# A change to a kernel

A Trainium2 kernel in raw Bass. Each change is traced through the code before it is run; then its result is given, and at the end why.

## The inputs

From the reference program:

~~~python
kernel_name = 'mk_sandwich_d1_jaxref_r8_2fe901'
~~~

The reference program's inputs, by name, type and shape:

~~~text
L0_attn_x: float32 [1, 2048, 128]
L0_attn_Wq: float32 [128, 128]
L0_attn_Wk: float32 [128, 128]
L0_attn_Wv: float32 [128, 128]
L0_attn_gq: float32 [8]
L0_attn_gk: float32 [8]
L0_attn_Wo: float32 [128, 128]
L0_attn_bo: float32 [128]
L0_attn_ln_w: float32 [128]
L0_attn_ln_b: float32 [128]
L0_ffn_ln_gamma: float32 [128]
L0_ffn_ln_beta: float32 [128]
L0_ffn_router_w: float32 [128, 8]
L0_ffn_gate_up_w: float32 [8, 128, 1024]
L0_ffn_down_w: float32 [8, 512, 128]
L0_ffn_shared_gate_up_w: float32 [128, 256]
L0_ffn_shared_down_w: float32 [128, 128]
~~~

## The kernel

This version passes the check below. Parts that the changes do not touch are left out, as marked.

~~~python
from contextlib import ExitStack
import concourse.bass as bass
from concourse import mybir
P = 128
T = 2048
D = 128
H = 16
HD = D // H
SLOTS = 4
G = 4
NG = H // G
TB = 512
SUB = TB // P
NB = T // TB
ST = T // P
E = 8
F = 512
FC = F // P
NQKV = 3 * D + H
NT = 15
NU = NT + 1
WE = 2 * F + FC * D
GS, DS = 3, 5
ROUNDS = NG * ST
LAG = 3
# ... lines 26 to 35 left out
ACT = mybir.ActivationFunctionType
AX_X = mybir.AxisListType.X
LOW_SLOT, HIGH_AGAIN, LOW_AGAIN = (1, 2), (2, 1), (3, 3)
C_ID, C_MA, C_MB, C_IO = 0, P, 2 * P, 3 * P
C_FULL, C_UPTO, C_TILE = C_IO + E, C_IO + E + SUB, C_IO + E + SUB + E * E
V_LNW, V_LNB, V_GAM, V_BET, V_GQ, V_GK, V_BO = 0, 1, 2, 3, 4, 5, 5 + HD
V_GROW, V_BROW = V_BO + D, V_BO + 2 * D
NCONST, NVEC = C_TILE + NT, 5 + HD + 3 * D
K_IDENT, K_UNDER, K_ONES = 0, P, 2 * P
# ... lines 45 to 54 stand in the diff
MAX_ROUND, BOUND_ROUND, SCALE_ROUND, SPLIT_ROUND = 17, 26, 29, 33
PROLOGUE = [("tokens", 0), ("project", 0), ("square", 0), ("tokens", 1), ("project", 1), ("high", 0),
            ("square", 1), ("turn", 0), ("tokens", 2), ("rounds", 1), ("high", 1), ("project", 2),
            ("square", 2), ("turn", 1), ("tokens", 3), ("rounds", 1), ("high", 2), ("project", 3), ("rounds", 1),
            ("square", 3), ("turn", 2), ("rounds", 2), ("high", 3), ("rounds", 3), ("turn", 3)]
WIDE_FROM = 9
def score_pair(n):
    return (n - 2 * WIDE_FROM) % 3 if n >= 2 * WIDE_FROM else n % 2
def scores_before(n):
    return max([m + 1 for m in range(max(n - 40, 0), n) if score_pair(m) == score_pair(n)], default=0)
PARTS = [(u, part) for u in range(1, NU) for part in (0, 1, 2)] + [(u, 1) for u in range(NU, NU + LAG)]
CARRIED_PARTS = PARTS[LAST_PART + 1 - FIRST_PART:]
def parts_in(i, k):
    parts = [(i - 1, *CARRIED_PARTS[n])
             for n, at in enumerate(CARRIED) if at == k and i > 1]
    parts += [(i, 0, part) for part, at in SHARED_PARTS.items() if at == k]
# ... lines 71 to 73 left out
def build(nc, x, wqkv, vecs, consts, ident16, wo, router, gu, down, out):
    ctx = ExitStack()
    with ctx:
        def sb(name, shape, dt=F32):
            return ctx.enter_context(nc.sbuf_tensor(name, shape, dt))
        def sem(name):
            return ctx.enter_context(nc.semaphore(name))
# ... lines 81 to 85 left out
        hid_hi = sb("hid_hi", [P, LAG, TB], F16)
        hid_lo = sb("hid_lo", [P, LAG, TB], F16)
        vg = sb("vg", [P, ST, H, HD])
        qT = sb("qT", [P, NG, TB], F16)
        coll = sb("coll", [P, NG, TB])
# ... lines 91 to 102 left out
        gu_ring = sb("gu_ring", [P, GS, 4 * F], F16)
        dn_ring = sb("dn_ring", [P, DS, 2 * FC * D], F16)
# ... lines 105 to 139 left out
        over = sb("over", [P, NT, E])
        tilef = sb("tilef", [P, NT])
        tile_e = sb("tile_e", [P, 2, NT], I32)
# ... lines 143 to 150 left out
        y_out = work[:, 14 * TB:14 * TB + NT * D].rearrange("p (n d) -> p n d", d=D)
        xg = work[:, 18 * TB:18 * TB + NT * D].bitcast(F16).rearrange("p (n d) -> p n d", d=2 * D)
# ... lines 153 to 160 left out
        gu_more = [kT_rows[:, n * 4 * F:(n + 1) * 4 * F] for n in range(4)] + [res_rows[:, n * 4 * F:(n + 1) * 4 * F] for n in (2, 3)]
        dn_more = [vg_rows[:, n * 2 * FC * D:(n + 1) * 2 * FC * D] for n in range(4)]
        NQK = 2 * SUB * H
        with ExitStack() as pro_ctx:
            def scratch(name, shape, dt=F32):
                return pro_ctx.enter_context(nc.sbuf_tensor(name, shape, dt))
# ... lines 167 to 177 left out
        raw = [m.rearrange("p (s n) -> p s n", s=SUB)
               for m in (pwork[:, TB:TB + SUB * NQKV], coll[:].rearrange("p g t -> p (g t)")[:, 0:SUB * NQKV])]
# ... lines 180 to 188 left out
        xs_dram = nc.dram_tensor("xs_dram", (NT * P, 2 * D), F16).ap()
        ys_dram = [nc.dram_tensor(f"ys_dram{n}", (NT * P, D), F32).ap() for n in (0, 1)]
        S = ctx.enter_context(nc.psum_tensor("S", [P, G, TB], F32))
        AV = ctx.enter_context(nc.psum_tensor("AV", [P, TB], F32))
        GB = ctx.enter_context(nc.psum_tensor("GB", [P, TB], F32))
        UO = ctx.enter_context(nc.psum_tensor("UO", [P, 2, TB], F32))
        UB, OB = UO[:, 0, :], UO[:, 1, :]
# ... lines 196 to 214 left out
        weights_saved = [sem(f"weights_saved{n}") for n in range(GS)]
        mask_ready = sem("mask_ready")
        rank_mm = sem("rank_mm")
        slot_ready = sem("slot_ready")
        tile_ready = sem("tile_ready")
        row_ready = sem("row_ready")
        scattered = sem("scattered")
        tiles_in = [sem(f"tiles_in{n}") for n in range(3)]
        tile_mm = sem("tile_mm")
        tile_turned = sem("tile_turned")
        gu_loaded = [sem(f"gu_loaded{n}") for n in range(GS)]
        dn_loaded = [sem(f"dn_loaded{n}") for n in range(DS)]
        gu_extra = [sem(f"gu_extra{n}") for n in range(len(gu_more))]
        dn_extra = [sem(f"dn_extra{n}") for n in range(len(dn_more))]
        y_ready = sem("y_ready")
        y_saved = sem("y_saved")
        y_gathered = [sem(f"y_gathered{n}") for n in (0, 1)]
        setup = sem("setup")
        pro = sem("pro")
        h_ready = sem("h_ready")
        hT_mm = sem("hT_mm")
        hT_ready = sem("hT_ready")
        qkv_mm = sem("qkv_mm")
        raw_ready = sem("raw_ready")
        sq_ready = sem("sq_ready")
        unit_ready = sem("unit_ready")
        hi_ready = sem("hi_ready")
        lo_ready = sem("lo_ready")
# ... lines 243 to 256 left out
        proj_read = sem("proj_read")
        place_ready = sem("place_ready")
# ... lines 259 to 265 left out
        up_mm = sem("up_mm")
        gate_clipped = sem("gate_clipped")
        prod_ready = sem("prod_ready")
        sg_ready = sem("sg_ready")
        hid_ready = sem("hid_ready")
        hid_high = sem("hid_high")
        hid_split = sem("hid_split")
        down_mm = sem("down_mm")
        out_ready = sem("out_ready")
# ... lines 275 to 310 stand in the diff
            return min(u + 2, NT)
        def tile_group(t):
            return 0 if t < 2 else 1 if t < 8 else 2
        def scale(n):
            return scl[:, n:n + 1]
        def score_banks(i, k, half):
            pair = score_pair(2 * (i * ROUNDS + k) + half)
            return UO[:] if pair == 2 else S[:, 2 * pair:2 * pair + 2, :]
        def turned_bank(b, n):
            dst = (q_out if b else qT[:]) if n < 2 else kT[:, :, b * TB:(b + 1) * TB]
            return dst[:, 2 * (n % 2):2 * (n % 2) + 2, :], (UB, OB)[n % 2].bitcast(F16).rearrange("p (g t) -> p g t", g=2)
        def rsqrt(link, v, y, t, halves=(0, 1)):
# ... lines 323 to 346 left out
        def wait(eng, s, value):
            if not isinstance(value, int) or value > 0:
                eng.wait_ge(s, value)
        block = ctx.enter_context(nc.Block())
        @block.sync
        def _(sp):
# ... lines 353 to 361 left out
            sp.dma_start(xs_dram.rearrange("(n p) d -> p n d", p=P),
                         gu_ring[:].rearrange("p n d -> p (n d)")[:, 0:NT * 2 * D].rearrange("p (n d) -> p n d", d=2 * D)).then_inc(xs_cleared, 16)
# ... lines 364 to 369 left out
                sp.dma_start(qT[:, g, :], q_dram[i + 1, :, g, :]).then_inc(q_staged[g], 16)
            def residual(i):
                wait(sp, out_ready, i - 2)
                sp.dma_start(x1[i % 2], x[:, (i - 1) * SUB:i * SUB, :]).then_inc(in_x1, 16)
            def save_weights(e):
                sp.wait_ge(weights_split, e + 1)
                sp.dma_start(gu_dram[e], gu_ring[:, e % GS, :]).then_inc(weights_saved[e % GS], 16)
                sp.dma_start(dn_dram[e], dn_ring[:, e % GS, :]).then_inc(weights_saved[e % GS], 16)
            def load_weights(i, t):
# ... lines 379 to 388 stand in the diff
                t0, t1 = ((0, 2), (2, 8), (8, NT))[n]
                if n == 0:
                    sp.wait_ge(scattered, i * 2 * SUB * 16)
                    wait(sp, tile_mm, (i - 1) * NT)
                sp.dma_start(xg[:, t0:t1, :], xs_dram[t0 * P:t1 * P, :].rearrange("(n p) d -> p n d", p=P)).then_inc(tiles_in[n], 16)
            def save_y(i, t):
# ... lines 395 to 401 stand in the diff
            def experts(i, attention):
# ... lines 403 to 418 stand in the diff
                for t in range(3):
                    load_weights(i, t)
                    if i > 1:
                        save_y(i - 1, NT - 5 + t)
                if i > 1:
                    save_y(i - 1, NT - 2)
                load_tiles(i, 0)
                if i > 1:
                    save_y(i - 1, NT - 1)
                load_tiles(i, 1)
                load_tiles(i, 2)
                for t in range(3, NT):
                    while attention and (staged + 1) * ST < FIRST_PART + 3 * (t - 3) + 2:
                        stage(i, staged)
                        staged += 1
# ... lines 434 to 442 stand in the diff
            stage(0, 0)
            sp.wait_ge(bound_ready, 1)
            sp.dma_start(bound_dram.rearrange("(p n) -> p n", n=3), bound[:]).then_inc(bound_saved, 16)
            sp.wait_ge(bound_saved, 16)
            sp.dma_start(bounds[:], bound_dram.partition_broadcast(P)).then_inc(in_bounds, 16)
            stage(0, 1)
            for e in range(E):
                save_weights(e)
            stage(0, 2)
# ... lines 452 to 454 left out
            for n in range(GS):
                sp.wait_ge(weights_saved[n], len(range(n, E, GS)) * 32)
# ... lines 457 to 460 left out
            save_result(NB - 1)
            save_result(NB)
# ... lines 463 to 466 left out
        def _(pool):
            nc.gpsimd.memset(gu_ring[:].rearrange("p n d -> p (n d)")[:, 0:NT * 2 * D], 0.0).then_inc(cleared, 1)
# ... lines 469 to 474 left out
            def scatter(i, pairs):
                if pairs[0] == 0:
                    pool.wait_ge(slot_ready, i)
                    pool.wait_ge(row_ready, i * 2)
                    if i == 1:
                        pool.wait_ge(xs_cleared, 16)
                    for n in range(3):
                        wait(pool, tiles_in[n], (i - 1) * 16)
                for n in pairs:
                    nc.gpsimd.indirect_dma_start(
                        xs_dram, bass.IndirectOffsetOnAxis(ap=slot[:, i % 2, n:n + 1], axis=0),
                        xrow[:, n % SUB, :], None).then_inc(scattered, 16)
            def gather(i, pairs):
                if pairs[0] == 0:
                    pool.wait_ge(y_saved, i * NT * 16)
                    if i == 1:
                        pool.wait_ge(q_saved, NB * 16)
                    if not late(i):
                        wait(pool, out_ready, i - 1)
                for n in pairs:
                    nc.gpsimd.indirect_dma_start(
                        (y_last if late(i) else y_tok)[:, n // SUB, n % SUB, :], None, ys_dram[i % 2],
                        bass.IndirectOffsetOnAxis(ap=slot[:, i % 2, n:n + 1], axis=0)).then_inc(y_gathered[i % 2], 16)
            def product(i, u):
                n = (i - 1) * NU + u
                pool.wait_ge(prod_ready, n + 1)
                pool.wait_ge(sg_ready, n + 1)
# ... lines 502 to 504 left out
            for i in range(1, NB + 1):
                if i == 1:
                    scatter(i, range(8))
                elif late(i):
                    scatter(i, range(8))
                    product(i - 1, NU - 2)
                    product(i - 1, NU - 1)
                else:
                    scatter(i, (0, 1, 2, 3))
                    product(i - 1, NU - 2)
                    scatter(i, (4, 5, 6, 7))
# ... lines 516 to 523 stand in the diff
        @block.scalar
        def _(act):
            for dst, src in ((const_sb, consts), (vec_sb, vecs), (id16, ident16)):
                act.dma_start(dst[:], src).then_inc(in_const, 16)
            act.wait_ge(setup, 1)
            nc.scalar.activation(twt[:, 0, 0, 0:1], sig_bias[:], ACT.Sigmoid).then_inc(act_warm, 1)
            def transposed(b):
                act.wait_ge(hT_mm, b + 1)
                wait(act, qkv_mm, b * SUB)
                nc.scalar.activation(hT, UB, ACT.Copy).then_inc(hT_ready, 1)
            def project(b):
                if b >= 2:
                    act.wait_ge(lo_ready, 2 * b - 2)
                for j in range(SUB):
                    act.wait_ge(qkv_mm, b * SUB + j + 1)
                    nc.scalar.activation(raw[b % 2][:, j, :], (GB, OB)[j % 2][:, 0:NQKV], ACT.Copy).then_inc(raw_ready, 1)
# ... lines 540 to 553 left out
            def silu(i, c):
                n = (i - 1) * NU + c
                act.wait_ge(gate_clipped, n + 1)
                if n >= 2:
                    act.wait_ge(hid_ready, n - 1)
                nc.scalar.activation(sg[c % 2], gate_c[c % 2], ACT.Sigmoid, scale=scale(S_SIG)).then_inc(sg_ready, 1)
            def tile_copied(i, t):
                act.wait_ge(tile_mm, (i - 1) * NT + t + 1)
                act.wait_ge(up_mm, (i - 1) * NU + t - 1 if t >= 3 else (i - 2) * NU + t + NT - 1)
                nc.scalar.activation(xT[:, t % 3, :], tile_bank(i, t), ACT.Copy).then_inc(tile_turned, 1)
            def hidden_high(i, c):
                n = (i - 1) * NU + c
                act.wait_ge(hid_ready, n + 1)
                if n >= LAG:
                    act.wait_ge(down_mm, n - LAG + 1)
                nc.scalar.activation(hid_hi[:, n % LAG], hid[c % 2], ACT.Copy).then_inc(hid_high, 1)
            def top_weights(i):
                act.wait_ge(diff_ready, i)
                nc.scalar.activation(twt[:, i % 2, 0, :], tdiff[:], ACT.Sigmoid, scale=-1.0).then_inc(twt_ready, 1)
                nc.scalar.activation(twt[:, i % 2, 1, :], tdiff[:], ACT.Sigmoid).then_inc(twt_ready, 1)
            def sigmoids(i, k):
                for half in (0, 1):
                    act.wait_ge(score_mm, i * 2 * ROUNDS + 2 * k + half + 1)
                    nc.scalar.activation(
                        res[:, k % 2, 2 * half:2 * half + 2, :].rearrange("p h t -> p (h t)"),
                        score_banks(i, k, half).rearrange("p h t -> p (h t)"), ACT.Sigmoid,
                        bias=-SHARP * THRESH, scale=SHARP / (QK_SCALE * QK_SCALE)).then_inc(sig_done, 1)
            def rounds(i, experts, first=0):
                for k in range(first, ROUNDS):
                    sigmoids(i, k)
                    if experts:
                        if k == ROUTE_ROUND:
                            top_weights(i)
                        for j, u, part in parts_in(i, k):
                            if part == 0:
# ... lines 589 to 603 left out
            for u, part in CARRIED_PARTS:
                if part == 0:
                    silu(NB - 1, u)
            for u in range(NU + 1):
                if u < NU:
                    silu(NB, u)
                if u == 0:
                    hidden_high(NB - 1, NU - 2)
                    hidden_high(NB - 1, NU - 1)
# ... lines 613 to 617 left out
        def _(pe):
            pe.wait_ge(in_qkv, 16)
            pe.wait_ge(in_const, 3 * 16)
            def turn_hidden(b, turned):
                pe.wait_ge(h_ready, b * SUB + SUB)
                wait(pe, qk_copied, 4 * turned)
                wait(pe, hT_ready, b)
                for j in range(SUB):
                    mm = nc.tensor.transpose(UB[:, j * P:(j + 1) * P], tok[:, j, :], ident)
                mm.then_inc(hT_mm, 1)
            def project_qkv(b, turned):
# ... lines 629 to 631 left out
                wait(pe, qk_copied, 4 * turned)
                for j in range(SUB):
                    wait(pe, raw_ready, max(b * SUB + j - 1, 0))
                    bank, h, n = (GB, OB)[j % 2], hT[:, j * P:(j + 1) * P], 2 * D + H
# ... lines 636 to 638 left out
            def turn_qk(b, projected, tokens):
# ... lines 640 to 642 left out
                for n in range(4):
# ... lines 644 to 647 left out
                    bank = (UB, OB)[n % 2][:].bitcast(F16)
                    for gg in (0, 1):
                        for j in range(SUB):
                            first = j * H + (2 * (n % 2) + gg) * G
                            mm = nc.tensor.transpose(
                                bank[:, gg * TB + j * P:gg * TB + (j + 1) * P],
                                split[:, n // 2, first:first + G, :, :].rearrange("p n s d -> p (n s d)"), id16[:, K_IDENT:K_IDENT + P])
                    mm.then_inc(qk_tr, 1)
            def scores(i, k):
# ... lines 657 to 659 left out
                elif s == 0:
                    pe.wait_ge(q_staged[g], i * 16)
                for j in range(G):
                    if j % 2 == 0:
                        wait(pe, sig_done, scores_before(2 * (i * ROUNDS + k) + j // 2))
# ... lines 665 to 671 left out
            def values(i, k):
                g, s = k // ST, k % ST
                if s == 0:
                    wait(pe, coll_ready, i * NG + g)
                if i == 0:
                    pe.wait_ge(vg_ready, s // SUB + 1)
                for j in range(G):
                    if j % 2 == 0:
                        pe.wait_ge(sig_done, i * 2 * ROUNDS + 2 * k + j // 2 + 1)
                    mm = nc.tensor.matmul(AV[32 * j:32 * j + HD, :], vg[:, s, G * g + j, :], res[:, k % 2, j, :],
                                          start=s == 0, stop=s == ST - 1)
                mm.then_inc(av_mm, 1)
            def gate_rows(i, g, readers):
                free(readers)
                if i == 0 and g == 0:
                    pe.wait_ge(setup, 7)
                nc.tensor.matmul(GB[:], gm_a[:], qT[:, g, :], start=True, stop=False)
                nc.tensor.matmul(GB[:], gm_b[:], qT[:, g, :], start=False, stop=True).then_inc(gateb_mm, 1)
            def project_first(i, g, readers):
                if g == 0:
                    free(readers)
# ... lines 693 to 695 left out
                for j in range(SUB):
                    nc.tensor.matmul(GB[:, j * D:(j + 1) * D], coll[:, g, j * P:(j + 1) * P], wo_sb[:, g, :],
                                     start=g == 0 and j == 0, stop=False)
            def project_last(i):
                pe.wait_ge(coll_ready, i * NG)
                for j in range(SUB):
                    mm = nc.tensor.matmul(GB[:, j * D:(j + 1) * D], coll[:, NG - 1, j * P:(j + 1) * P], wo_sb[:, NG - 1, :],
                                          start=False, stop=j == SUB - 1)
                mm.then_inc(proj_mm, 1)
            def turn_tokens(i):
                pe.wait_ge(n2_ready, i)
                for j in range(SUB):
                    mm = nc.tensor.transpose(GB[:, j * P:(j + 1) * P], tok[:, j, :], ident)
                mm.then_inc(n2_mm, 1)
            def route(i):
                pe.wait_ge(xn_ready, i * 3 - 2)
                for j in range(SUB):
                    mm = nc.tensor.matmul(GB[:, j * E:(j + 1) * E], xnT[:, j * P:(j + 1) * P], rws[:], start=True, stop=True)
                mm.then_inc(router_mm, 1)
            def free(readers):
                for s, value in readers:
                    wait(pe, s, value)
            def rank(i, readers):
                free(readers)
                pe.wait_ge(mask_ready, i)
                under, ones = id16[:, K_UNDER:K_UNDER + P], id16[:, K_ONES:K_ONES + P]
                for j in range(SUB):
                    for m in range(j + 1):
                        nc.tensor.matmul(GB[:, j * E:(j + 1) * E], under if m == j else ones, mask[:, m, :], start=m == 0, stop=m == j)
                for m in range(SUB):
                    mm = nc.tensor.matmul(GB[:, SUB * E:(SUB + 1) * E], ones, mask[:, m, :], start=m == 0, stop=m == SUB - 1)
                mm.then_inc(rank_mm, 1)
            def turn_tile(i, t):
                pe.wait_ge(tiles_in[tile_group(t)], i * 16)
                if t >= 2 and late(i):
                    pe.wait_ge(tile_turned, (i - 1) * NT + t - 1)
# ... lines 732 to 734 left out
            def three_passes(bank, w_hi, w_lo, v_hi, v_lo, first=True, last=True):
                for n, (w, v) in enumerate(((w_hi, v_hi), (w_hi, v_lo), (w_lo, v_hi))):
                    mm = nc.tensor.matmul(bank, w, v, start=first and n == 0, stop=last and n == 2)
# ... lines 738 to 748 left out
            def gate(i, u, readers):
                n, m = (i - 1) * NU + u, (i - 1) * NT + u - 1
                free(readers)
                if u == 0:
                    pe.wait_ge(xn_ready, i * 3)
                    pe.wait_ge(weights_split, E + 1)
                else:
                    pe.wait_ge(tile_turned, m + 1)
                    pe.wait_ge(*gu_place(i, u - 1)[1:])
                expand(gate_bank(i, u), u, i, 0).then_inc(gate_mm, 1)
                return [(gate_clipped, n + 1)]
            def up(i, u, readers):
                n, m = (i - 1) * NU + u, (i - 1) * NT + u - 1
                free(readers)
                expand(up_bank(i, u), u, i, 1).then_inc(up_mm, 1)
                return [(prod_ready, n + 1)]
            def shared_out(i, readers):
                n = (i - 1) * NU
                free(readers)
                pe.wait_ge(hid_split, n + 1)
                for j in range(SUB):
                    t = slice(j * P, (j + 1) * P)
                    mm = three_passes(shared_bank(i)[:, j * D:(j + 1) * D], hid_hi[:, n % LAG, t], hid_lo[:, n % LAG, t],
                                      dn_shared[:, 0:D], dn_shared[:, D:2 * D])
                mm.then_inc(down_mm, 1)
                return [(y_ready, n + 1)]
            def hidden_out(i, u, readers):
                n, m = (i - 1) * NU + u, (i - 1) * NT + u - 1
                free(readers)
                pe.wait_ge(hid_split, n + 1)
                pe.wait_ge(*dn_place(i, u - 1)[1:])
                w = dn_place(i, u - 1)[0].rearrange("p (h c d) -> p h c d", h=2, c=FC)
                for c in range(FC):
                    t = slice(c * P, (c + 1) * P)
                    mm = three_passes(y_bank(i, u), hid_hi[:, n % LAG, t], hid_lo[:, n % LAG, t], w[:, 0, c, :], w[:, 1, c, :],
                                      c == 0, c == FC - 1)
                mm.then_inc(down_mm, 1)
                return [(y_ready, n + 1)]
            def turn_tiles(i, u, readers):
                free(readers)
                for t in turned_with(u):
                    turn_tile(i, t)
                return [(tile_turned, (i - 1) * NT + turned_until(u))]
            def unit_part(i, u, part, readers):
                if part == 0:
                    return gate(i, u, readers)
                if part == 2:
                    return up(i, u, readers)
                read = []
                if u > LAG:
                    read += hidden_out(i, u - LAG, readers)
                if turned_with(u):
                    read += turn_tiles(i, u, [] if u > LAG else readers)
                return read
            def rounds(i, experts, first=0):
                readers = [(gateb_copied, i * NG)] if experts else [(qk_copied, 4 * NB)]
                for k in range(first, ROUNDS):
                    parts = parts_in(i, k)
                    scores(i, k)
                    if experts:
                        if k == OUT_ROUND:
                            project_last(i)
                            readers = [(proj_read, i)]
                        if k == TURN_ROUND:
                            free(readers)
                            turn_tokens(i)
                        if k == ROUTE_ROUND:
                            route(i)
                            readers = [(diff_ready, i)]
                        if k == RANK_ROUND:
                            rank(i, readers)
                            readers = [(place_ready, i)]
                    for j, u, part in parts[:1]:
                        readers = unit_part(j, u, part, readers)
                    if PROJECT_ROUND <= k < PROJECT_ROUND + NG - 1:
                        project_first(i, k - PROJECT_ROUND, readers)
                    if k > 0:
                        values(i, k - 1)
                    elif i > 0:
                        values(i - 1, ROUNDS - 1)
                    if (i, LAG, 1) in parts:
                        readers = shared_out(i, readers)
                    for j, u, part in parts[1:]:
                        readers = unit_part(j, u, part, readers)
                    if k in GATE_ROUNDS:
                        g = GATE_ROUNDS.index(k)
                        gate_rows(i, g, readers)
                        readers = [(gateb_copied, i * NG + g + 1)]
            def late_out(i, u):
                n = (i - 1) * NU + u
                if u == 0:
                    shared_out(i, [(prod_ready, n + LAG)])
                else:
                    hidden_out(i, u, [(y_ready, n - 1)])
            done, tokens, projected, turned = 0, 0, 0, 0
            for what, b in PROLOGUE:
# ... lines 845 to 847 left out
                elif what == "project":
                    project_qkv(b, turned)
                    projected += 1
                elif what == "turn":
                    turn_qk(b, projected, tokens)
                    turned += 1
                elif what == "rounds":
                    for k in range(done, done + b):
                        scores(0, k)
                        if k > 0:
                            values(0, k - 1)
                    done += b
            rounds(0, False, done)
            for i in range(1, NB):
# ... lines 862 to 880 stand in the diff
                    late_out(NB, u - LAG)
                turn_tiles(NB, u, [])
                if u > 0:
                    up(NB, u, [(prod_ready, n - 1)] + ([(y_ready, (NB - 1) * NU + 1)] if u == LAG + 1 else []))
            for u in range(NU - LAG, NU):
                late_out(NB, u)
        @block.vector
        def _(dve):
            v = nc.vector
            v.memset(sig_bias[:], -SHARP * THRESH).then_inc(setup, 1)
            v.memset(AV[:], 0.0).then_inc(setup, 1)
            v.memset(pause[:], 0.0).then_inc(out_saved, 16)
            s_var, s_t, s_fac = (small[:, n, :] for n in range(3))
            def stats(link, src, first=0, count=SUB):
# ... lines 895 to 900 left out
                aggregate(link, first, count)
            def aggregate(link, first=0, count=SUB):
                for j in range(count):
                    ins = v.bn_aggr(mv[:, first + j, :], bst[:, j, :])
# ... lines 905 to 922 left out
            def tokens(b):
                wait(dve, hT_mm, b)
# ... lines 925 to 985 left out
            def collapse(i, g):
                dve.wait_ge(av_mm, i * ROUNDS + (g + 1) * ST)
                dve.wait_ge(gateb_copied, i * NG + g + 1)
                if g == 0:
                    wait(dve, proj_mm, i)
                v.tensor_tensor(coll[:, g, :], AV[:], gate_q[:], ALU.mult).then_inc(coll_ready, 1)
            def attention_out(i, link):
                dve.wait_ge(proj_mm, i)
                sums = []
                for j in range(SUB + 1):
                    if j < SUB:
                        link.count(v.tensor_tensor(tok[:, j, :], GB[:, j * D:(j + 1) * D], vec_sb[:, V_BO:V_BO + D], ALU.add))
# ... lines 998 to 1002 left out
                dve.memset(pause[:], 0.0).then_inc(proj_read, 1)
# ... lines 1004 to 1015 left out
                if i > 1:
                    unit_part(i - 1, *CARRIED_PARTS[0])
# ... lines 1018 to 1025 left out
            def expert_in(i):
                dve.wait_ge(n2_mm, i)
                v.tensor_scalar(xnT, GB[:], scale(S_GAM), scale(S_BET), ALU.mult, ALU.add).then_inc(xn_ready, 1)
# ... lines 1029 to 1037 left out
            def rows_split(i):
                wait(dve, scattered, (i - 1) * 2 * SUB * 16)
# ... lines 1040 to 1042 left out
            def choose(i, link):
                dve.wait_ge(router_mm, i)
                link(v.tensor_copy(logit[:], GB[:, 0:SUB * E].rearrange("p (s e) -> p s e", s=SUB)), alone=True)
# ... lines 1046 to 1063 left out
            def places(i, link):
                dve.wait_ge(rank_mm, i)
                k4 = const_sb[:, C_FULL:C_FULL + SUB]
                under = const_sb[:, C_UPTO:C_UPTO + E * E].rearrange("p (a b) -> p a b", a=E)
                link(v.tensor_tensor(full[:], GB[:, SUB * E:(SUB + 1) * E].unsqueeze(2).to_broadcast([P, E, SUB]),
                                     k4.unsqueeze(1).to_broadcast([P, E, SUB]), ALU.is_gt))
                link(v.tensor_reduce(tiles[:], full[:], AX_X, ALU.add))
                link(v.tensor_tensor(upto[:], tiles[:].unsqueeze(1).to_broadcast([P, E, E]), under, ALU.mult))
                link(v.tensor_reduce(ends[:], upto[:], AX_X, ALU.add))
                link(v.tensor_tensor(starts[:], ends[:], tiles[:], ALU.subtract))
                v.scalar_tensor_tensor(out=place[:], in0=starts[:].unsqueeze(1).to_broadcast([P, SUB, E]), scalar=float(P),
                                       in1=GB[:, 0:SUB * E].rearrange("p (s e) -> p s e", s=SUB), op0=ALU.mult, op1=ALU.add).then_inc(place_ready, 1)
                dve.wait_ge(place_ready, i)
                link(v.tensor_tensor(picked[:], hot[:], place[:].unsqueeze(1).to_broadcast([P, 2, SUB, E]), ALU.mult))
                link(v.tensor_reduce(slotf[:], picked[:].rearrange("p n s e -> p (n s) e"), AX_X, ALU.add))
                v.tensor_copy(slot[:, i % 2, :], slotf[:]).then_inc(slot_ready, 1)
                link(v.tensor_tensor(over[:], const_sb[:, C_TILE:C_TILE + NT].unsqueeze(2).to_broadcast([P, NT, E]),
                                     ends[:].unsqueeze(1).to_broadcast([P, NT, E]), ALU.is_ge))
                link(v.tensor_reduce(tilef[:], over[:], AX_X, ALU.add))
                v.tensor_scalar(tile_e[:, i % 2, :], tilef[:], float(E - 1), None, ALU.min).then_inc(tile_ready, 1)
            def hidden(i, u, part):
                n = (i - 1) * NU + u
                if part == 0:
# ... lines 1087 to 1089 left out
                    v.tensor_scalar(gate_c[u % 2], gate_bank(i, u), scale(S_HI), scale(S_LO), ALU.min, ALU.max).then_inc(gate_clipped, 1)
                else:
                    dve.wait_ge(up_mm, n + 1)
                    dve.wait_ge(gate_clipped, n + 1)
                    if n >= 2:
                        dve.wait_ge(hid_ready, n - 1)
                    v.scalar_tensor_tensor(out=prod[u % 2], in0=gate_c[u % 2], scalar=scale(S_PROD), in1=up_bank(i, u),
                                           op0=ALU.mult, op1=ALU.mult).then_inc(prod_ready, 1)
            def hidden_low(i, u):
                n = (i - 1) * NU + u
                if not high_by_act(i, u):
                    dve.wait_ge(hid_ready, n + 1)
                    if n >= LAG:
                        dve.wait_ge(down_mm, n - LAG + 1)
                    v.tensor_copy(hid_hi[:, n % LAG], hid[u % 2]).then_inc(hid_high, 1)
                dve.wait_ge(hid_high, n + 1)
                v.tensor_tensor(hid_lo[:, n % LAG], hid[u % 2], hid_hi[:, n % LAG], ALU.subtract).then_inc(hid_split, 1)
            def tile_copied(i, t):
                dve.wait_ge(tile_mm, (i - 1) * NT + max(t + 1, 2))
                if t >= 3 or i > 1:
                    dve.wait_ge(up_mm, (i - 1) * NU + t - 1 if t >= 3 else (i - 2) * NU + t + NT - 1)
                v.tensor_copy(xT[:, t % 3, :], tile_bank(i, t)).then_inc(tile_turned, 1)
            def outputs(i, u):
                dve.wait_ge(down_mm, (i - 1) * NU + u + 1)
# ... lines 1114 to 1122 stand in the diff
                outputs(i, NU - LAG + n)
            def unit_part(i, u, part):
                if part == 0:
                    hidden(i, u, 0)
                elif part == 1:
                    if not late(i):
                        for t in turned_with(u):
                            tile_copied(i, t)
                        if u > LAG:
                            outputs(i, u - LAG)
                    if late(i) and u < LAG:
                        outputs(i - 1, NU - LAG + u)
                    elif late(i):
                        outputs(i, u - LAG)
                    if late(i) and u < 2:
                        hidden_low(i - 1, NU - 2 + u)
                    elif 2 <= u < NU + 2:
                        hidden_low(i, u - 2)
                    if u == LAG and not late(i):
                        outputs(i, u - LAG)
                else:
                    hidden(i, u, 2)
# ... lines 1145 to 1154 left out
            def scale_all():
# ... lines 1156 to 1171 left out
                link(v.tensor_tensor(col_of(S_OUT), col_of(S_SIG), power[:, 2:3], ALU.mult))
                link(v.tensor_scalar(col_of(S_OUT), col_of(S_OUT), 2.0 ** (HID_BITS - X_TOP), None, ALU.mult))
# ... lines 1174 to 1177 left out
            def split_weights(e):
                if e < E:
                    gu_to, dn_to = gu_ring[:, e % GS, :], dn_ring[:, e % GS, :]
                    if e == 0:
                        dve.wait_ge(xs_cleared, 16)
                    if e >= GS:
                        dve.wait_ge(weights_saved[e % GS], e // GS * 32)
# ... lines 1185 to 1187 left out
                for s, to, src in ((S_W, gu_to, gu_in(e)), (S_D, dn_to, down_in(e))):
                    w = to.shape[1] // 2
                    link.count(v.tensor_scalar(to[:, 0:w], src, scale(s), None, ALU.mult))
                    hi.append(link.n)
                for n, (s, to, src) in enumerate(((S_W, gu_to, gu_in(e)), (S_D, dn_to, down_in(e)))):
                    w = to.shape[1] // 2
                    link.after(hi[n])
                    ins = v.scalar_tensor_tensor(out=to[:, w:2 * w], in0=src, scalar=scale(s), in1=to[:, 0:w],
# ... lines 1196 to 1200 left out
            def finish(i, link, step):
                y = y_last if late(i) else y_tok
# ... lines 1203 to 1223 left out
            def gates(i, g):
                dve.wait_ge(gateb_mm, i * NG + g + 1)
                wait(dve, coll_ready, i * NG + g)
                v.tensor_scalar(gate_q[:], GB[:], 1.0 / QK_SCALE, None, ALU.mult).then_inc(gateb_copied, 1)
            def rounds(i, experts):
                for k in range(ROUNDS):
                    if experts:
                        if k == OUT_ROUND:
                            attention_out(i, link)
                        if k == TURN_ROUND:
                            expert_in(i)
                        if k == ROUTE_ROUND:
# ... lines 1236 to 1243 stand in the diff
                        if k == SPLIT_SHARED_ROUND:
                            shared_in(i)
                    else:
                        if MAX_ROUND <= k < MAX_ROUND + E + 1:
                            weight_max(k - MAX_ROUND)
                        if k == BOUND_ROUND:
                            bound_all()
                        if k == SCALE_ROUND:
                            scale_all()
# ... lines 1253 to 1256 left out
                    elif k == 0 and i > 0:
                        collapse(i - 1, NG - 1)
                    if k in GATE_ROUNDS:
                        gates(i, GATE_ROUNDS.index(k))
                    if i > 1 and k in FINISH_ROUNDS:
                        finish(i - 1, link, FINISH_ROUNDS.index(k))
            rounds(0, False)
            for i in range(1, NB):
                rounds(i, True)
            collapse(NB - 1, NG - 1)
            attention_out(NB, link)
# ... lines 1268 to 1275 stand in the diff
                    shared_in(NB)
            for u in range(NU):
                for part in (0, 2, 1) if u == 0 else (0, 1, 2):
                    unit_part(NB, u, part)
            for n in range(LAG):
                drain(NB, n)
            for i in (NB - 1, NB):
                for step in range(7):
                    finish(i, link, step)
def _layout(inputs):
# ... lines 1286 to 1290 left out
    first = (rows[:, None] % 32) < 16
    consts = np.concatenate([np.eye(P), same_head & first, same_head & ~first,
                             np.broadcast_to(np.arange(E), (P, E)), np.broadcast_to(P * np.arange(SUB), (P, SUB)),
                             np.broadcast_to(np.tri(E).reshape(1, -1), (P, E * E)),
                             np.broadcast_to(np.arange(NT), (P, NT))], axis=1).astype(f)
# ... lines 1296 to 1329 left out
~~~

## The check

Each version is built for the chip and then run in the instruction-level simulator with its race detector on. The run must end, and the outputs must be finite and agree with the reference within bounds. A version can fail by a data race, a semaphore race, a deadlock, NaN or inf, wrong values, a read of memory that it has not written, or a refusal by the build. The simulator fills memory that was never written with NaN and refuses most reads of bytes that still belong to an earlier tile.

## Change 1, to the kernel above

~~~diff
--- before.py
+++ after.py
@@ -45,10 +45,10 @@
 S_X, S_W, S_D, S_HI, S_LO, S_SIG, S_PROD, S_OUT, S_GAM, S_BET, S_RX = range(11)
 X_TOP, HID_BITS = 14, 22
 OUT_ROUND, TURN_ROUND, ROUTE_ROUND, RANK_ROUND = 1, 8, 9, 11
-FINISH_ROUNDS = (37, 38, 40, 41, 43, 44, 46)
+FINISH_ROUNDS = (38, 41, 44, 50, 53, 56, 59)
 FIRST_PART, LAST_PART = 23, 60
-CARRIED = (5, 12, 13, 14, 15, 16, 17, 18, 19, 20)
-SPLIT_SHARED_ROUND = 13
+CARRIED = (5, 13, 14, 15, 16, 17, 18, 19, 20, 20)
+SPLIT_SHARED_ROUND = 14
 SHARED_PARTS = {0: 21, 1: 21, 2: 22}
 PROJECT_ROUND = LAST_PART + 1
 GATE_ROUNDS = (ST - 1, 2 * ST - 1, 3 * ST - 1, LAST_PART)
@@ -275,36 +275,39 @@
         out_saved = sem("out_saved")
         def late(i):
             return i == NB
+        def in_tail(i, u):
+            return late(i) or i == NB - 1 and u >= NU - 2
         def gate_bank(i, u):
-            return S[:, 0, :] if late(i) and u % 2 else GB[:]
+            return S[:, 0, :] if in_tail(i, u) and u % 2 else GB[:]
         def up_bank(i, u):
-            return (S[:, 1, :] if u % 2 else UB) if late(i) else GB[:]
+            return (S[:, 1, :] if u % 2 else UB) if in_tail(i, u) or (i, u) == (NB - 1, NU - 3) else GB[:]
         def shared_bank(i):
             return UB if late(i) else GB[:]
         def y_bank(i, u):
-            return ((OB if u % 2 else AV[:]) if late(i) or (i == NB - 1 and u >= NU - LAG) else GB[:])[:, 0:D]
+            return ((OB if u % 2 else AV[:]) if late(i) or i == NB - 1 and u >= NU - 5 else GB[:])[:, 0:D]
         def tile_bank(i, t):
             return S[:, 2 + t % 2, :].bitcast(F16)[:, 0:2 * P] if late(i) else GB[:].bitcast(F16)[:, (2 + t % 2) * 2 * P:(3 + t % 2) * 2 * P]
         def high_by_act(i, u):
             return late(i) or i == NB - 1 and u >= NU - 2
-        def place_of(i, t, ring, loaded, more, extra, first):
-            if late(i) and first <= t < first + len(more):
-                return more[t - first], extra[t - first], 16
-            m = (i - 1) * NT + (t - len(more) if late(i) and t >= first else t)
-            return ring[:, m % len(loaded), :], loaded[m % len(loaded)], (m // len(loaded) + 1) * 16
-        def reader_of(i, t, depth, more, first):
-            if late(i) and first <= t < first + len(more):
+        def y_rows(i):
+            return (coll[:].rearrange("p g t -> p (g t)")[:, 0:NT * D].rearrange("p (n d) -> p n d", d=D) if late(i) else y_out)
+        def place_of(i, t, ring, loaded, more, extra):
+            m, depth = (i - 1) * NT + t, len(loaded)
+            if late(i):
+                use, n = divmod(t, len(more) + depth)
+                if n < len(more):
+                    return more[n], extra[n], (use + 1) * 16
+                m = (i - 1) * NT + n - len(more)
+            return ring[:, m % depth, :], loaded[m % depth], (m // depth + 1) * 16
+        def reader_of(i, t, depth, more):
+            if late(i) and t < len(more):
                 return 0
-            v = (t - len(more) if late(i) and t >= first else t) - depth
-            if v < 0:
-                i, v = i - 1, v + NT
-            elif late(i) and v >= first:
-                v += len(more)
-            return (i - 1) * NU + v + 2 if i > 0 else 0
+            m = (i - 1) * NT + t - depth - (len(more) if late(i) else 0)
+            return m // NT * NU + m % NT + 2 if m >= 0 else 0
         def gu_place(i, t):
-            return place_of(i, t, gu_ring, gu_loaded, gu_more, gu_extra, 1)
+            return place_of(i, t, gu_ring, gu_loaded, gu_more, gu_extra)
         def dn_place(i, t):
-            return place_of(i, t, dn_ring, dn_loaded, dn_more, dn_extra, 0)
+            return place_of(i, t, dn_ring, dn_loaded, dn_more, dn_extra)
         def turned_with(u):
             return (0, 1) if u == 0 else tuple(range(u + 1, min(u + 2, NT)))
         def turned_until(u):
@@ -379,10 +382,10 @@
                 e = sp.value_load(tile_e[0:1, i % 2, t:t + 1], min_val=0, max_val=E - 1)
                 if late(i) and t == 0:
                     sp.wait_ge(av_mm, NB * ROUNDS)
-                wait(sp, up_mm, reader_of(i, t, GS, gu_more, 1))
+                wait(sp, up_mm, reader_of(i, t, GS, gu_more))
                 to, loaded, _ = gu_place(i, t)
                 sp.dma_start(to, gu_dram[bass.ds(e, 1)].rearrange("o p n -> p (o n)")).then_inc(loaded, 16)
-                wait(sp, down_mm, reader_of(i, t, DS, dn_more, 0))
+                wait(sp, down_mm, reader_of(i, t, DS, dn_more))
                 to, loaded, _ = dn_place(i, t)
                 sp.dma_start(to, dn_dram[bass.ds(e, 1)].rearrange("o p n -> p (o n)")).then_inc(loaded, 16)
             def load_tiles(i, n):
@@ -395,7 +398,7 @@
                 if t == 0:
                     wait(sp, y_gathered[i % 2], (i - 1) // 2 * 2 * SUB * 16)
                 sp.wait_ge(y_ready, (i - 1) * NU + t + 2)
-                sp.dma_start(ys_dram[i % 2][t * P:(t + 1) * P, :], y_out[:, t, :]).then_inc(y_saved, 16)
+                sp.dma_start(ys_dram[i % 2][t * P:(t + 1) * P, :], y_rows(i)[:, t, :]).then_inc(y_saved, 16)
             def save_result(i):
                 sp.wait_ge(out_ready, i)
                 sp.dma_start(out[:, (i - 1) * SUB:i * SUB, :], result).then_inc(out_saved, 16)
@@ -403,16 +406,17 @@
                 staged = 0
                 sp.wait_ge(tile_ready, i)
                 if late(i):
-                    for t in range(5):
+                    for t in range(3):
                         load_weights(i, t)
                     for n in range(3):
                         load_tiles(i, n)
                     for t in range(5):
+                        load_weights(i, 3 + t)
                         save_y(i - 1, NT - 5 + t)
-                        load_weights(i, 5 + t)
-                    for t in range(10, NT):
+                    for t in range(8, NT):
                         load_weights(i, t)
-                        save_y(i, t - 10)
+                        if t >= 10:
+                            save_y(i, t - 10)
                     for t in range(5, NT):
                         save_y(i, t)
                     return
@@ -434,9 +438,9 @@
                     load_weights(i, t)
                     if t >= 6:
                         save_y(i, t - 6)
-                    if t == 11 and 1 < i < NB:
-                        save_result(i - 1)
                 save_y(i, NT - 6)
+                if i > 1:
+                    save_result(i - 1)
                 for g in range(staged, NG if attention else 0):
                     stage(i, g)
             sp.wait_ge(q_saved, 16 * NB)
@@ -516,8 +520,8 @@
                     product(i - 1, NU - 1)
                 for u in range(NU if late(i) else NU - 2):
                     product(i, u)
-                    if late(i) and 1 <= u <= 2 * SUB:
-                        gather(i - 1, (u - 1,))
+                    if late(i) and 7 <= u < 7 + 2 * SUB:
+                        gather(i - 1, (u - 7,))
                     elif 1 < i < NB and 1 <= u <= SUB:
                         gather(i - 1, (2 * u - 2, 2 * u - 1))
             gather(NB, range(8))
@@ -862,19 +866,21 @@
                 rounds(i, True)
             values(NB - 1, ROUNDS - 1)
             project_last(NB)
-            readers = unit_part(NB - 1, *CARRIED_PARTS[0], [(proj_read, NB)])
-            free(readers)
+            unit_part(NB - 1, *CARRIED_PARTS[0], [])
+            pe.wait_ge(proj_read, NB)
             turn_tokens(NB)
             route(NB)
             rank(NB, [(diff_ready, NB)])
-            readers = [(place_ready, NB)]
-            for u, part in CARRIED_PARTS[1:-LAG]:
-                readers = unit_part(NB - 1, u, part, readers)
+            for u in (NU - 2, NU - 1):
+                n = (NB - 2) * NU + u
+                gate(NB - 1, u, [(place_ready, NB)] if u % 2 == 0 else [])
+                hidden_out(NB - 1, u - LAG, [])
+                up(NB - 1, u, [(prod_ready, n - 1)])
             for u in range(NU):
                 n = (NB - 1) * NU + u
-                gate(NB, u, readers if u == 0 else [(gate_clipped, n - 1)] if u >= 2 else [])
+                gate(NB, u, [(gate_clipped, n - 1)])
                 if u == 0:
-                    up(NB, u, [])
+                    up(NB, u, [(prod_ready, n - 1)])
                 if u < LAG:
                     late_out(NB - 1, NU - LAG + u)
                 else:
@@ -1114,9 +1120,9 @@
                 if u == 0:
                     v.tensor_scalar(acc[i % 2], shared_bank(i).rearrange("p (s d) -> p s d", s=SUB), scale(S_OUT), None, ALU.mult).then_inc(y_ready, 1)
                     return
-                if u == 1:
+                if u == 1 and not late(i):
                     wait(dve, y_saved, (i - 1) * NT * 16)
-                v.tensor_scalar(y_out[:, u - 1, :], y_bank(i, u), scale(S_OUT), None, ALU.mult).then_inc(y_ready, 1)
+                v.tensor_scalar(y_rows(i)[:, u - 1, :], y_bank(i, u), scale(S_OUT), None, ALU.mult).then_inc(y_ready, 1)
             def drain(i, n):
                 if n < 2:
                     hidden_low(i, NU - 2 + n)
@@ -1236,8 +1242,8 @@
                             choose(i, link)
                             rows_scaled(i, link)
                         if k == RANK_ROUND:
+                            places(i, link)
                             rows_split(i)
-                            places(i, link)
                         for j, u, part in parts_in(i, k):
                             if k != CARRIED[0]:
                                 unit_part(j, u, part)
@@ -1268,8 +1274,8 @@
             expert_in(NB)
             choose(NB, link)
             rows_scaled(NB, link)
+            places(NB, link)
             rows_split(NB)
-            places(NB, link)
             for u, part in CARRIED_PARTS[1:-LAG]:
                 unit_part(NB - 1, u, part)
                 if u == NU - 2 and part == 0:
~~~

### Trace

1. The diff, hunk by hunk.
 - Constants: `FINISH_ROUNDS`, `CARRIED` and `SPLIT_SHARED_ROUND` move.
 - Bank helpers: `in_tail` is new. `gate_bank`, `up_bank` and `y_bank` send block 3's last units to S, UB, OB and AV.
 - `y_rows`: block 4's expert outputs go to `coll` instead of `y_out`.
 - `place_of`/`reader_of`: late weight slots now cycle with `divmod`, the extra slots first.
 - SP: call sites follow; `save_y` reads `y_rows`; the late load/save order changes; `save_result(i - 1)` moves after `save_y(i, NT - 6)`.
 - Pool: the late `gather(i - 1)` moves from u = 1..8 to u = 7..14.
 - PE tail: an explicit loop for units 14 and 15, with new readers.
 - DVE: `outputs` drops the `y_saved` wait when late; `places` goes before `rows_split`, twice.

2. Constants. PARTS has 45 + 3 = 48 entries. Rounds 23..60 take 38, leaving 10: (13,2), (14,0..2), (15,0..2), (16,1), (17,1), (18,1). `CARRIED` has 10 entries, two of them at round 20, which `parts[:1]` and `parts[1:]` both serve. All are ahead of the shared parts at 21. This closes.

3. Does the moved `save_result` hang SP? `save_y(i, 9)` needs `outputs(i, 10)`, issued by part (13,1), index 37, round 60. The last finish step is at round 59, so `out_ready` arrives independently of SP's later work. `stage(i, 3)` follows, for query rows first needed in round 48 of the next block. No cycle appears.

4. PSUM in the tail. `up(3,13)` writes S bank 1 with no readers. S bank 1 last held scores; `values(3, 63)` has already waited for `sig_done` over all of block 3, so this closes. `up(3,14)` writes UB, with n = 46 and `(prod_ready, 45)`, which covers only unit 12. Is unit 13's product still reading S bank 1? PE waited on `(place_ready, 4)` in `gate(3,14)`. DVE issues `places(4)` after `attention_out(4)`, which runs `unit_part(i - 1, *CARRIED_PARTS[0])`, and the VectorE queue is FIFO per the Trainium skill's PSUM page. The `up_bank` read precedes that increment, so it closes.

5. Other tail banks. `gate(4,0)` writes GB after `gate_clipped` 47, which covers unit 14. `up(4,0)` writes UB after `prod_ready` 47. `gate(4,1)` writes S bank 0 after 48, covering unit 15. `hidden_out(3,11)` uses OB, 12 uses AV, and 13 uses OB after `y_ready` 44, which covers unit 11. AV's collapse was covered by `coll_ready` in `project_last`. These hold.

6. `y_rows` late: `coll` has 4 * 512 = 2048 columns and 15 * 128 = 1920 are used. `project_last(4)` is the last reader, and DVE waited for `proj_mm` 4 in `attention_out(4)`. This closes.

7. The dropped DVE wait `wait(dve, y_saved, (i - 1) * NT * 16)` for i = 4. Pool's `gather(3)` waits for `y_saved` 3 * 15 * 16 = 720. Can block 4's saves count toward it? `save_y(4, 0)` waits for `y_ready` 50 and `y_gathered[0]` 128, from block 2's gather. Neither follows the landing of `save_y(3, 14)`. So the count is no longer strictly block 3's own. All these saves leave SP in order, but the Trainium skill's DMA page says completion is not FIFO per issuing engine. This is a real weakness; whether it is met depends on a block 3 save lagging several units behind.

8. `place_of`, gate/up weights, GS = 3, six extra slots, period 9. t = 0..5 use the extra slots at 16. t = 6..8 give m = 45..47, ring slots 0..2, threshold 16 * 16 = 256, matching 15 earlier loads per slot. t = 9..14 use the extra slots at 32; `reader_of(4, 9)` gives m = 45 and value 50, unit 1's `up`. Correct.

9. `place_of`, down weights, DS = 5, four extra slots, period 9. t = 0..3: extra slots at 16. t = 4..8: n = 4..8, m = 45..49, ring slots 0..4, threshold (45 // 5 + 1) * 16 = 160. Nine earlier loads gave 144, so 160 is right. t = 9..12: extra slots at 32. t = 13: `divmod(13, 9)` = (1, 4), and `m = (i - 1) * NT + n - len(more)` = 45 + 4 - 4 = 45. The slot is 0 and the threshold is 160 again, because `use` is absent from this line. t = 14 gives m = 46, slot 1, 160 again.

10. Does something else order the second load? SP's load for t = 13 waits `down_mm` at m = 49, that is 48 + 4 + 2 = 54, `hidden_out(4,5)`, so the overwrite of tile 4's weights is guarded. The consumer `hidden_out(4,14)` does `pe.wait_ge(*dn_place(i, u - 1)[1:])`, which is `dn_loaded[0]` >= 160, already met by tile 4's load. The load of tile 13 brings 176, for which no wait exists.

11. Indirect order: `gate(4,14)` waits for the gate/up load of tile 13, issued before the down load. `gate(4,15)` waits for tile 14's gate/up load, issued after it but before tile 14's down load. `hid_split` comes from DVE, without any tie to SP's load. So PE's read of `dn_ring[:, 1, :]` for tile 14 and the DMA write into it are unordered on every schedule.

12. `places` before `rows_split`: `slot[:, i % 2, :]` was last read by `gather(i - 2)`, which `finish(i - 2)` consumed in block i - 1, ahead on DVE. `rows_split` keeps its own `scattered` wait. Nothing breaks.

13. Weighing: the stale 160 threshold leaves tile 14's down load unordered with the matmuls that read it, certain on every schedule. The `y_saved` count of step 7 is a second, softer candidate, naming a semaphore race. The forecast is a data race in `dn_ring` between SP's late loads and PE's `hidden_out` in block 4.

Verdict before the run: it fails with a data race (chance of passing: 4 in 100).

### Result

The version failed with a semaphore race.

~~~text
SemaphoreRace: Pool (I-1985) waits for semaphore $150 y_saved >= 720, which can be met by SP (I-1350) (incremented it to 704), SP (I-1373) (incremented it to 720) and also by SP (I-1462) (incremented it to 752), SP (I-1485) (incremented it to 768): on hardware the wait may pass after either.
~~~

## Trying a fix

Step 7 found this: `gather(3)` waits for 720, block 3's total, while block 4's saves bring 752 and 768 unordered. A separate block 4 semaphore preserves the dropped `outputs` wait. Steps 9 to 11's missing `use * depth` in `place_of` is mended too.

~~~diff
--- before.py
+++ after.py
@@ -229,4 +229,5 @@
         y_ready = sem("y_ready")
         y_saved = sem("y_saved")
+        y_saved_late = sem("y_saved_late")
         y_gathered = [sem(f"y_gathered{n}") for n in (0, 1)]
         setup = sem("setup")
@@ -298,5 +299,5 @@
                 if n < len(more):
                     return more[n], extra[n], (use + 1) * 16
-                m = (i - 1) * NT + n - len(more)
+                m = (i - 1) * NT + use * depth + n - len(more)
             return ring[:, m % depth, :], loaded[m % depth], (m // depth + 1) * 16
         def reader_of(i, t, depth, more):
@@ -399,5 +400,5 @@
                     wait(sp, y_gathered[i % 2], (i - 1) // 2 * 2 * SUB * 16)
                 sp.wait_ge(y_ready, (i - 1) * NU + t + 2)
-                sp.dma_start(ys_dram[i % 2][t * P:(t + 1) * P, :], y_rows(i)[:, t, :]).then_inc(y_saved, 16)
+                sp.dma_start(ys_dram[i % 2][t * P:(t + 1) * P, :], y_rows(i)[:, t, :]).then_inc(y_saved_late if late(i) else y_saved, 16)
             def save_result(i):
                 sp.wait_ge(out_ready, i)
@@ -491,5 +492,5 @@
             def gather(i, pairs):
                 if pairs[0] == 0:
-                    pool.wait_ge(y_saved, i * NT * 16)
+                    pool.wait_ge(y_saved_late if late(i) else y_saved, (1 if late(i) else i) * NT * 16)
                     if i == 1:
                         pool.wait_ge(q_saved, NB * 16)
~~~

Only blocks 1 to 3 now raise `y_saved`, so 720 is its last value; `gather(4)` waits for 240 on the new semaphore. Late tiles 13 and 14 use m = 50 and 51, ring slots 0 and 1, threshold 176. The remaining risks are a left-out wait that expects block 4's saves in `y_saved`, the semaphore total, and another race in the tail that the first message hid. The printed counts close, so a pass is more likely than not. Chance of passing: 77 in 100.

The patched version passed the check.

The pass confirms that the patched version is free of the reported race; it was not run on a chip. The patch cures it: no save of block 4 raises `y_saved`. The try's "preserves the dropped `outputs` wait" is false as worded: that wait stays absent for block 4, and the separate semaphore makes the order that it gave unneeded. The price is one more semaphore. The `use * depth` hunk was not tested alone, so no run proves it.

## Why change 1 failed

The rule comes from the message and agrees with the Trainium skill's DMA page: with two DMAs in flight on one semaphore, a later one's engine increments can fill the count before the earlier one has landed. An uncounted increment is safe when it is ordered after the wait or after the increments that the wait counted.

Before the change, DVE's `wait(dve, y_saved, (i - 1) * NT * 16)` in `outputs(4, 1)` gave the second order. It held back `y_ready` 50, for which `save_y(4, 0)` waits. A chip could be harmed (not run): `gather(3)` could read rows of `ys_dram[1]` that have not yet landed.

The second fault, in `dn_ring`, is read from the code and shown by no run. Its rule is that a wait at a value which a slot's earlier load already reached orders nothing after the slot's next load.

The trace in hindsight. Step 7 had the missing order: "Neither follows the landing of `save_y(3, 14)`". It then went wrong with "whether it is met depends on a block 3 save lagging several units behind", and step 13 called it "softer". A check of ordering needs no lag, only the missing order.

Step 13 also ranked the `dn_ring` fault first for being certain, without placing the two in time. `gather(3)` is issued on Pool from u = 7, while `hidden_out(4, 14)` runs on PE after the main tail loop. The printed `7 <= u < 7 + 2 * SUB` and `late_out(NB, u)` for the last LAG units show which is met earlier.

For tile 14's down load, steps 9 to 11 stand by the code, though the result does not show that race. The patched version does not have it, since its `place_of` counts `use * depth` into `m`.

To carry over. When a change drops a wait because its buffer moved, check whether that wait also kept later DMA increments of a shared semaphore behind another queue's wait, or behind the increments that this other wait counts. Where two faults stand, rank them by which is reached first in the run.
